# A change to a kernel

A Trainium2 kernel in Tile for eight cores. Each change is traced through the code before it is run; then its result is given, and at the end why.

## The inputs

From the reference program:

~~~python
kernel_name = 'mk_seq_postln_d1_jaxref_r8_ef3ef9'
_drawn_inputs = setup_float32
def setup_float32(seed: int=0):
    np.random.seed(seed)
    _w = jnp.asarray
    def _L0_attn_setup():
        import jax, jax.numpy as jnp
        import numpy as np
        HIDDEN = 512
        NHQ = 32
        NHKV = 8
        HEAD_DIM = HIDDEN // NHQ
        THETA = 10000.0
        def _rope(x, theta_base):
            b, h, s, d = x.shape
            inv_freq = 1.0 / theta_base ** (jnp.arange(0, d, 2, dtype=jnp.float32)[:d // 2] / d)
            freqs = jnp.arange(s, dtype=jnp.float32)[:, None] * inv_freq[None, :]
            cos = jnp.cos(freqs).astype(x.dtype)
            sin = jnp.sin(freqs).astype(x.dtype)
            x1, x2 = (x[..., :d // 2], x[..., d // 2:])
            return jnp.concatenate([x1 * cos - x2 * sin, x2 * cos + x1 * sin], axis=-1)
        key = jax.random.key(0)
        ks = jax.random.split(key, 5)
        std = 1.0 / np.sqrt(HIDDEN)
        x = jax.random.normal(ks[0], (2, 256, HIDDEN), dtype=jnp.float32)
        Wq = jax.random.normal(ks[1], (HIDDEN, HIDDEN), dtype=jnp.float32) * std
        Wk = jax.random.normal(ks[2], (HIDDEN, NHKV * HEAD_DIM), dtype=jnp.float32) * std
        Wv = jax.random.normal(ks[3], (HIDDEN, NHKV * HEAD_DIM), dtype=jnp.float32) * std
        Wo = jax.random.normal(ks[4], (HIDDEN, HIDDEN), dtype=jnp.float32) * std
        return {'x': x, 'Wq': Wq, 'Wk': Wk, 'Wv': Wv, 'Wo': Wo}
    _L0_attn_in = _L0_attn_setup()
    def _L0_ffn_setup():
        import jax, jax.numpy as jnp
        import numpy as np
        TOP_K = 2
        key = jax.random.key(0)
        k0, k1, k2 = jax.random.split(key, 3)
        B, S, D, H, E = (4, 256, 512, 512, 8)
        sc = 1.0 / np.sqrt(D).astype(np.float32)
        x = jax.random.normal(k0, (B, S, D), dtype=jnp.float32)
        W_gate = jax.random.normal(k1, (D, E), dtype=jnp.float32) * sc
        b_gate = jnp.zeros((E,), dtype=jnp.float32)
        W_e = jax.random.normal(k2, (E, D, H), dtype=jnp.float32) * sc
        b_e = jnp.zeros((E, H), dtype=jnp.float32)
        return {'x': x, 'W_gate': W_gate, 'b_gate': b_gate, 'W_e': W_e, 'b_e': b_e}
    _L0_ffn_in = _L0_ffn_setup()
    _d = {'L0_attn_x': _L0_attn_in['x'], 'L0_attn_Wq': _L0_attn_in['Wq'], 'L0_attn_Wk': _L0_attn_in['Wk'], 'L0_attn_Wv': _L0_attn_in['Wv'], 'L0_attn_Wo': _L0_attn_in['Wo'], 'L0_ffn_W_gate': _L0_ffn_in['W_gate'], 'L0_ffn_b_gate': _L0_ffn_in['b_gate'], 'L0_ffn_W_e': _L0_ffn_in['W_e'], 'L0_ffn_b_e': _L0_ffn_in['b_e']}
    _x0 = _d['L0_attn_x']
    _d['L0_attn_x'] = jax.random.normal(jax.random.fold_in(jax.random.key(0), 1), (2, 1024, 512), dtype=_x0.dtype)
    del _x0
    return _d
def setup_float32(seed=0):
    import zlib
    import numpy as np
    out = dict(_drawn_inputs(seed))
    spreads = {'L0_ffn_b_gate': (0.0, 0.1), 'L0_ffn_b_e': (0.0, 0.1)}
    factors = {}
    for name, (base, spread) in spreads.items():
        noise = np.random.default_rng([zlib.crc32(name.encode()), seed]).standard_normal(out[name].shape)
        drawn = base * np.exp(spread * noise) if base else spread * noise
        out[name] = jnp.asarray(drawn.astype(out[name].dtype))
    for name, factor in factors.items():
        out[name] = (out[name] * factor).astype(out[name].dtype)
    return out
def setup_inputs():
    return {k: jnp.asarray(v).astype(jnp.bfloat16) for k, v in setup_float32(0).items()}
~~~

## The kernel

This version passes the check below.

~~~python
from contextlib import ExitStack
import ml_dtypes
import numpy as np
import concourse.bass as bass
from concourse import mybir
from concourse.libnrt import PhysicalAddress, get_dma_mask_from_physical, logical_to_physical_core_id
BF = mybir.dt.bfloat16
F32 = mybir.dt.float32
F16 = mybir.dt.float16
ALU = mybir.AluOpType
ACTF = mybir.ActivationFunctionType
ENG = mybir.EngineType
AX = mybir.AxisListType
S, D, NH, NKV, HD, E = 1024, 512, 32, 8, 16, 8
P = 128
def input_shard_spec():
    return {"L0_attn_x": ("core_a", None, None)}
def _tables():
    inv = 1.0 / 10000.0 ** (np.arange(0, HD, 2, dtype=np.float32) / HD)
    fr = np.arange(S, dtype=np.float32)[:, None] * inv[None, :]
    cos, sin = np.cos(fr), np.sin(fr)
    cosf = np.concatenate([cos, cos], 1)
    sinf = np.concatenate([-sin, sin], 1)
    g = 32 * np.arange(4)[:, None, None] + np.arange(32)[None, None, :]
    tok = 4 * (128 * np.arange(2)[:, None, None, None] + g[None]) + np.arange(4)[None, None, :, None]
    kt = np.zeros((P, 2, 4, 4, 32), np.float32)
    for j in range(4):
        kt[32 * j:32 * j + 16] = np.moveaxis(cosf[tok], -1, 0)
        kt[32 * j + 16:32 * j + 32] = np.moveaxis(sinf[tok], -1, 0)
    qt = np.zeros((4, P, 2, 32), np.float32)
    for i in range(4):
        t = 4 * (128 * np.arange(2)[None, :] + np.arange(128)[:, None]) + i
        qt[i, :, :, :16] = cosf[t]
        qt[i, :, :, 16:] = sinf[t]
    m, j, r, g = np.ogrid[:64, :2, :4, :32]
    tm = np.stack([np.where(4 * (32 * j + g) + r <= 4 * m + i, 0.0, -1e30).reshape(64, 256) for i in range(4)])
    mk = np.zeros((4, P, 32), np.float32)
    for i in range(4):
        for r in range(4):
            for g in range(32):
                mk[i, 32 * r + g] = (4 * g + r <= 4 * np.arange(32) + i)
    return kt.reshape(P, 1024), qt.reshape(4, P, 64), mk, tm
def kernel(tc, ins, outs):
    nc = tc.nc
    x, out = ins["L0_attn_x"], outs[0]
    Wq, Wk, Wv, Wo = (ins["L0_attn_" + n] for n in ("Wq", "Wk", "Wv", "Wo"))
    Wg, bg, We, be = (ins["L0_ffn_" + n] for n in ("W_gate", "b_gate", "W_e", "b_e"))
    kt_np, qt_np, mk_np, tm_np = _tables()
    bfnp = ml_dtypes.bfloat16
    ktab_d = nc.inline_tensor(kt_np.astype(np.float16), name="ktab")
    qtab_d = nc.inline_tensor(qt_np.astype(np.float32), name="qtab")
    mask_d = nc.inline_tensor(mk_np.astype(bfnp), name="cmask")
    tmask_d = nc.inline_tensor(tm_np.astype(bfnp), name="tmaskd")
    id_np = np.concatenate([np.eye(P), np.tile(np.eye(64), (2, 1))], 1).astype(np.float32)
    id_d = nc.inline_tensor(id_np.astype(bfnp), name="ident")
    nbe_d = nc.dram_tensor("nbe_dram", [E, D], BF)
    pid = nc.partition_id()
    ii = pid & 3
    with ExitStack() as st:
        cst = st.enter_context(tc.sbuf_pool(name="cst", bufs=1))
        wk2 = st.enter_context(tc.sbuf_pool(name="wk2", bufs=2))
        ppool = st.enter_context(tc.sbuf_pool(name="pp", bufs=6))
        rpool = st.enter_context(tc.sbuf_pool(name="rp", bufs=6))
        psS = st.enter_context(tc.psum_pool(name="psS", bufs=2))
        psO = st.enter_context(tc.psum_pool(name="psO", bufs=1))
        psM = st.enter_context(tc.psum_pool(name="psM", bufs=3))
        idf = cst.tile([P, P + 64], BF, name="ident_sb")
        ident = idf[:, 0:P]
        fold = idf[:, P:P + 64]
        x_sb = [cst.tile([P, 4, D], BF, name=f"x_sb{t}") for t in range(2)]
        Wk_sb = cst.tile([P, 4, 128], BF, name="Wk_sb")
        Wv_sb = cst.tile([P, 4, 128], BF, name="Wv_sb")
        Wq_sb = cst.tile([P, 4, D], BF, name="Wq_sb")
        ktab = cst.tile([P, 2, 512], F16, name="ktab_sb")
        qtab = cst.tile([P, 2, 32], F32, name="qtab_sb")
        mask = cst.tile([P, 32], BF, name="mask_sb")
        xod = cst.tile([64, 4, D], BF, name="xod")
        ones = cst.tile([P, P], BF, name="ones")
        Wo_sb = cst.tile([P, 4, D], BF, name="Wo_sb")
        Wg_sb = cst.tile([P, 4, E], BF, name="Wg_sb")
        We_sb = cst.tile([P, E, 4, D], BF, name="We_sb")
        bgb = cst.tile([P, E], BF, name="bgb")
        bE = cst.tile([E, D], BF, name="bE")
        nbE = cst.tile([E, D], BF, name="nbE")
        nb2 = cst.tile([P, 4, D], BF, name="nb2")
        warm = cst.tile([P, 512], BF, name="warm")
        scr = cst.tile([P, 1], F32, name="scr")
        mhalf = cst.tile([P, 1], F32, name="mhalf")
        half = cst.tile([P, 1], F32, name="half")
        epsc = cst.tile([P, 1], F32, name="epsc")
        nc.vector.memset(warm[:], 0.0)
        nc.vector.memset(mhalf[:], -0.5)
        xv = x.rearrange("o (t p r) d -> (o t) p (r d)", t=2, p=P, r=4)
        nc.sync.dma_start(out=x_sb[0][:].rearrange("p r d -> p (r d)"), in_=xv[0])
        nc.scalar.dma_start(out=idf[:], in_=id_d[:, :])
        nc.scalar.dma_start(out=Wk_sb[:], in_=Wk.rearrange("(p k) n -> p k n", p=P))
        nc.sync.dma_start(out=Wq_sb[:], in_=Wq.rearrange("(p k) n -> p k n", p=P))
        nc.scalar.dma_start(out=ktab[:].rearrange("p t n -> p (t n)"), in_=ktab_d[:, :])
        nc.scalar.dma_start(out=Wv_sb[:], in_=Wv.rearrange("(p k) n -> p k n", p=P))
        nc.sync.dma_start(out=qtab[:].rearrange("p t n -> p (t n)"), in_=qtab_d[bass.ds(ii, 1), :, :].rearrange("o p n -> (o p) n"))
        nc.sync.dma_start(out=mask[:], in_=mask_d[bass.ds(ii, 1), :, :].rearrange("o p n -> (o p) n"))
        nc.sync.dma_start(out=Wo_sb[:], in_=Wo.rearrange("(p k) n -> p k n", p=P))
        nc.sync.dma_start(out=x_sb[1][:].rearrange("p r d -> p (r d)"), in_=xv[1])
        xov = x.rearrange("o (s p r) d -> p (o s) r d", s=4, p=64, r=4)
        xon = xov[:, :, bass.ds(ii, 1), :].rearrange("p s r d -> p s (r d)")
        nc.sync.dma_start(out=xod[0:64], in_=xon)
        nc.sync.dma_start(out=Wg_sb[:], in_=Wg.rearrange("(p k) n -> p k n", p=P))
        nc.sync.dma_start(out=bE[:], in_=be[:, :])
        nc.sync.dma_start(out=bgb[:], in_=bg.rearrange("(o e) -> o e", o=1).to_broadcast([P, E]))
        for e in range(E):
            nc.sync.dma_start(out=We_sb[:, e], in_=We[e].rearrange("(p k) n -> p k n", p=P))
        def warmup(n, wps=None):
            if wps is None:
                wps = psM.tile([P, 512], F32, name="wps", tag="m")[:]
            for i in range(n):
                nc.tensor.matmul(wps, lhsT=warm[:, 0:P], rhs=warm[:, 0:wps.free_size()], start=True, stop=True)
        Vaug = cst.tile([P, 8, 8, 32], BF, name="Vaug")
        WkE = cst.tile([P, 4, 8, 2, HD], BF, name="WkE")
        xT = [cst.tile([P, 4, 4, P], BF, name=f"xT{t}") for t in range(2)]
        KT = [cst.tile([P, 2, 4, P], BF, name=f"KT{t}") for t in range(2)]
        QT = [cst.tile([P, 2, 4, P], BF, name=f"QT{t}") for t in range(2)]
        WoC = cst.tile([P, 4, D], BF, name="WoC")
        mxd = cst.tile([P, 4, 64], BF, name="mxd")
        O_tok = [cst.tile([64, D], BF, name=f"O_tok{s}") for s in range(4)]
        wmean = cst.tile([P, 4], F32, name="wmean")
        pinv = cst.tile([P, 1], BF, name="pinv")
        ninv = cst.tile([P, 1], BF, name="ninv")
        xhl = cst.tile([P, 4], F32, name="xhl")
        wtree = cst.tile([P, 4, 512], F32, name="wtree")
        land = [cst.tile([64, 8, 2 if i == 0 else 1, D], BF, name=f"land{i}") for i in range(3)]
        groups = [list(range(8))]
        mine = cst.tile([1, 1], F32, name="mine")
        every = cst.tile([1, 8, 1], F32, name="every")
        good = cst.tile([1, 1], mybir.dt.int32, name="good")
        rcpA = cst.tile([64, 8, 16], F32, name="rcpA")
        nmask = cst.tile([P, 32], F32, name="nmask")
        tmask = cst.tile([64, 256], BF, name="tmask")
        shared = [l[:] for l in land]
        st_cc = st.enter_context(ExitStack())
        cc = st_cc.enter_context(tc.collective(replica_groups=groups, shared_outs=shared + [every[:]], sems=4))
        def x_tr(t, r, act):
            o = xT[t][:].rearrange("p k b (r g) -> p r k b g", r=4)
            ps = psM.tile([P, 4, P], BF, name="xps", tag="m")
            for k in range(4):
                nc.tensor.transpose(ps[:, k, :], x_sb[t][:, r, k::4], ident)
            eng = nc.scalar.copy if act else nc.vector.tensor_copy
            eng(out=o[:, r], in_=ps[:].rearrange("p k (b g) -> p k b g", b=4))
        qps, qab, qds = {}, {}, {}
        xqs_ = {}
        def xq_copy(t):
            xq = xqs_[t] = wk2.tile([P, 4, P], BF, name="xq")
            xqs = xT[t][:].rearrange("p k b (r g) -> p (k b) r g", r=4)[:, :, bass.ds(ii, 1), :]
            nc.vector.tensor_copy(out=xq[:].rearrange("p k (b g) -> p (k b) g", b=4), in_=xqs.rearrange("p c r g -> p c (r g)"))
        def q_proj(t):
            xq = xqs_[t]
            qps[t] = psM.tile([P, D], F32, name="qp", tag="m")
            for k in range(4):
                nc.tensor.matmul(qps[t][:], lhsT=xq[:, k], rhs=Wq_sb[:, k], start=k == 0, stop=k == 3)
        def q_rope(t, f):
            qa = wk2.tile([P, 16, HD], F32, name="qa")
            qb = wk2.tile([P, 16, HD], F32, name="qb")
            qd = qds[t, f] = wk2.tile([P, 4, 4, 2, HD], BF, name="qd")
            qpv = qps[t][:].rearrange("p (f h d) -> p f h d", f=2, h=16)[:, f]
            cosb = qtab[:, t, 0:16].unsqueeze(1).to_broadcast([P, 16, HD])
            s0 = qtab[:, t, 16:24].unsqueeze(1).to_broadcast([P, 16, 8])
            s1 = qtab[:, t, 24:32].unsqueeze(1).to_broadcast([P, 16, 8])
            nc.vector.tensor_tensor(out=qa[:], in0=qpv, in1=cosb, op=ALU.mult)
            nc.vector.tensor_tensor(out=qb[:, :, 0:8], in0=qpv[:, :, 8:16], in1=s0, op=ALU.mult)
            nc.vector.tensor_tensor(out=qb[:, :, 8:16], in0=qpv[:, :, 0:8], in1=s1, op=ALU.mult)
            nc.vector.tensor_tensor(out=qd[:, :, :, 0, :].rearrange("p q j d -> p j q d"),
                                    in0=qa[:].rearrange("p (j q) d -> p j q d", j=4),
                                    in1=qb[:].rearrange("p (j q) d -> p j q d", j=4), op=ALU.add)
            qdf = qd[:].rearrange("p q j c d -> p (q j) c d")
            nc.vector.tensor_copy(out=qdf[:, :, 1, :], in_=qdf[:, :, 0, :])
        def q_tr(t, f, act):
            qtp = psM.tile([P, 4, P], BF, name="qtp", tag="m")
            qdv = qds[t, f][:].rearrange("p q j c d -> p q (j c d)")
            for q in range(4):
                nc.tensor.transpose(qtp[:, q], qdv[:, q], ident)
            (nc.scalar.copy if act else nc.vector.tensor_copy)(out=QT[t][:, f], in_=qtp[:])
        def k_proj(t, hf):
            kp = psM.tile([P, 512], F32, name="kp", tag="m")
            for k in range(4):
                nc.tensor.matmul(kp[:], lhsT=WkE[:, k, 4 * hf:4 * hf + 4].rearrange("p g c d -> p (g c d)"),
                                 rhs=xT[t][:, k].rearrange("p r q -> p (r q)"), start=k == 0, stop=k == 3)
            nc.vector.tensor_tensor(out=KT[t][:, hf].rearrange("p r q -> p (r q)"), in0=kp[:], in1=ktab[:, t], op=ALU.mult)
        def v_proj(t, act=False):
            vp = psM.tile([P, 4, 128], F32, name="vp", tag="m")
            for jb in range(4):
                for k in range(4):
                    nc.tensor.matmul(vp[:, jb], lhsT=xT[t][:, k, jb], rhs=Wv_sb[:, k], start=k == 0, stop=k == 3)
            (nc.scalar.copy if act else nc.vector.tensor_copy)(out=Vaug[:, 4 * t:4 * t + 4, :, 0:16].rearrange("p j g d -> p (j g) d"),
                                  in_=vp[:].rearrange("p j (g d) -> p (j g) d", g=8))
        def wo_mean():
            src = Wo_sb[:]
            for i in range(9):
                n = 256 >> i
                nxt = wtree[:, :, 512 - 2 * n:512 - n]
                nc.gpsimd.tensor_tensor(out=nxt, in0=src[:, :, 0:n], in1=src[:, :, n:2 * n], op=ALU.add)
                src = nxt
            nc.gpsimd.tensor_scalar(out=wmean[:], in0=src.rearrange("p k o -> p (k o)"), scalar1=1.0 / D, scalar2=None, op0=ALU.mult)
        def wo_center(k):
            nc.gpsimd.tensor_tensor(out=WoC[:, k:k + 2], in0=Wo_sb[:, k:k + 2], in1=wmean[:, k:k + 2].unsqueeze(2).to_broadcast([P, 2, D]), op=ALU.subtract)
        def x_mean():
            mp = psM.tile([P, 4], F32, name="mp", tag="m")
            for s in range(4):
                for h in range(2):
                    for k in range(4):
                        nc.tensor.matmul(mp[64 * h:64 * h + 64, s:s + 1], lhsT=xqs_[s // 2][:, k, 64 * (s % 2):64 * (s % 2) + 64], rhs=ninv[:],
                                         start=k == 0, stop=k == 3)
            hi = wk2.tile([P, 4], BF, name="xhi")
            nc.vector.tensor_copy(out=hi[:], in_=mp[:])
            nc.vector.tensor_copy(out=xhl[0:64], in_=hi[0:64])
            nc.vector.tensor_tensor(out=xhl[64:128], in0=mp[64:128], in1=hi[64:128], op=ALU.subtract)
            nc.gpsimd.tensor_tensor(out=mxd[:], in0=fold.unsqueeze(1).to_broadcast([P, 4, 64]),
                                    in1=xhl[:].unsqueeze(2).to_broadcast([P, 4, 64]), op=ALU.mult)
        pts, OTt = {}, {}
        def diag_mask(eng, pt):
            pm = pt[:, :, :, 0:128].rearrange("p u q (b n) -> p (u q) b n", b=2)[:, :, :, 0:32]
            eng.tensor_tensor(out=pm, in0=pm, in1=mask[:].unsqueeze(1).unsqueeze(1).to_broadcast([P, 8, 2, 32]), op=ALU.mult)
        def scores(g, on_dve=False):
            s, hf, pr = g
            t, h = divmod(s, 2)
            q0 = 64 * h
            dgl = pr == s
            nB = 32 if dgl else 64
            w = 64 + nB
            sps = []
            for jp in range(2):
                sp = psS.tile([P, 2, 512], F32, name="sp", tag="s")
                spv = sp[:, :, 0:4 * w].rearrange("p u (q n) -> p u q n", q=4)
                sps.append(spv)
                for b in range(2):
                    j = 2 * pr + b
                    tk, jb = divmod(j, 4)
                    o0, n = (0, 64) if b == 0 else (64, nB)
                    for u in range(2):
                        jj = 2 * jp + u
                        nc.tensor.matmul(spv[:, u, :, o0:o0 + n], lhsT=KT[tk][32 * jj:32 * jj + 32, hf, jb],
                                         rhs=QT[t][32 * jj:32 * jj + 32, hf, :, q0 + 64 - n:q0 + 64], start=True, stop=True)
            pts[g] = []
            for jp in range(2):
                pt = ppool.tile([P, 2, 4, 128], BF, name="pt")
                nc.scalar.activation(out=pt[:, :, :, 0:w], in_=sps[jp], func=ACTF.Exp, scale=0.25)
                if dgl and not on_dve and jp == 0:
                    diag_mask(nc.gpsimd, pt)
                pts[g].append(pt)
        def pv(g):
            s, hf, pr = g
            nB = 32 if pr == s else 64
            if hf == 0 and pr == 0:
                OTt[s] = psO.tile([P, 2, 4, 64], F32, name="OTs")
            OT = OTt[s][:, hf]
            for b in range(2):
                j = 2 * pr + b
                o0, n = (0, 64) if b == 0 else (64, nB)
                for jj in range(4):
                    nc.tensor.matmul(OT[32 * jj:32 * jj + 32, :, 64 - n:64], lhsT=Vaug[:, j, 4 * hf + jj, :],
                                     rhs=pts[g][jj // 2][:, jj % 2, :, o0:o0 + n], start=j == 0, stop=j == 2 * s + 1)
        def o_fin(s, hf, act):
            ots = wk2.tile([P, 4, 64], BF, name="ots")
            (nc.scalar.copy if act else nc.vector.tensor_copy)(out=ots[:], in_=OTt[s][:, hf])
            def rest():
                otp = psM.tile([64, 4, 4, 32], BF, name="otp", tag="m")
                for q in range(4):
                    nc.tensor.transpose(otp[:, q].rearrange("p j c -> p (j c)"), ots[:, q], ident)
                rcp = rcpA[:, 2 * s + hf].rearrange("p (q j o) -> p q j o", q=4, o=1)
                nc.vector.reciprocal(out=rcp, in_=otp[:, :, :, 16:17])
                ov = O_tok[s][:].rearrange("p (f j q d) -> p f q j d", f=2, j=4, q=4)
                nc.vector.tensor_tensor(out=ov[:, hf], in0=otp[:, :, :, 0:16], in1=rcp.to_broadcast([64, 4, 4, 16]), op=ALU.mult)
            return rest
        def ffn(blk, tail):
            segs = (blk,)
            W = 64
            nz = E // 2
            outs_ = [slice(0, 64), slice(64, P)]
            y2 = land[0][:, 0, blk] if blk < 2 else land[blk - 1][:, 0, 0]
            v = {}
            def a():
                o2 = psM.tile([P, 4, W], BF, name="o2", tag="m")
                for i, s in enumerate(segs):
                    for k in range(4):
                        nc.tensor.transpose(o2[:, k, 64 * i:64 * i + 64], O_tok[s][:, k::4], ident[0:64, 0:64])
                v["OTn"] = wk2.tile([P, 4, W], BF, name="OTn")
                (nc.scalar.copy if tail else nc.vector.tensor_copy)(out=v["OTn"][:], in_=o2[:])
                v["sT"] = psM.tile([P, 4, W], F32, name="sT", tag="m")
            def wS():
                warmup(2, v["sT"][:].rearrange("p k w -> p (k w)"))
            def b():
                sT = v["sT"]
                for i, s in enumerate(segs):
                    cs = slice(64 * i, 64 * i + 64)
                    nc.tensor.matmul(sT[:, :, cs], lhsT=ones[:], rhs=mxd[:, s].unsqueeze(1).to_broadcast([P, 4, 64]), start=i == 0, stop=False)
                    for k in range(4):
                        nc.tensor.matmul(sT[:, k, cs], lhsT=xod[0:64, s, k::4], rhs=ident[0:64, 0:64], start=False, stop=False)
                for k in range(4):
                    for c in range(4):
                        nc.tensor.matmul(sT[:, k], lhsT=WoC[:, c, k::4], rhs=v["OTn"][:, c], start=False, stop=k == 3 and c == 3)
                xh = v["xh"] = wk2.tile([P, 2, 4, W], BF, name="xh")
                nc.vector.tensor_copy(out=xh[:, 0], in_=sT[:])
                v["sq"] = wk2.tile([P, 4, W], BF, name="sq")
                if tail:
                    nc.scalar.activation(out=v["sq"][:], in_=xh[:, 0], func=ACTF.Square)
                else:
                    nc.gpsimd.tensor_tensor(out=v["sq"][:], in0=xh[:, 0], in1=xh[:, 0], op=ALU.mult)
                nc.vector.tensor_tensor(out=xh[:, 1], in0=sT[:], in1=xh[:, 0], op=ALU.subtract)
            def gate():
                lp = v["lp"] = psM.tile([P, E + 1], F32, name="lp", tag="m")
                for k in range(4):
                    for hs in outs_:
                        nc.tensor.matmul(lp[hs, E:E + 1], lhsT=v["sq"][:, k], rhs=pinv[:], start=k == 0, stop=False)
                for a_ in range(2):
                    for k in range(4):
                        for hs in outs_:
                            nc.tensor.matmul(lp[hs, 0:E], lhsT=v["xh"][:, a_, k], rhs=Wg_sb[:, k], start=False, stop=a_ == 1 and k == 3)
                sd = v["sd"] = wk2.tile([P, 1], F32, name="sd")
                if tail:
                    nc.scalar.activation(out=sd[:], in_=lp[:, E:E + 1], func=ACTF.Sqrt, bias=epsc[:])
                else:
                    ve = wk2.tile([P, 1], F32, name="ve")
                    nc.vector.tensor_scalar(out=ve[:], in0=lp[:, E:E + 1], scalar1=1e-5, scalar2=None, op0=ALU.add)
                    nc.gpsimd.tensor_tensor(out=sd[:], in0=ve[:], in1=half[:], op=ALU.pow)
            def lg():
                lg = v["lg"] = wk2.tile([P, E], F32, name="lg")
                nc.vector.scalar_tensor_tensor(out=lg[:], in0=bgb[:], scalar=v["sd"][:], in1=v["lp"][:, 0:E], op0=ALU.mult, op1=ALU.add)
            def top2():
                lg = v["lg"]
                m8 = wk2.tile([P, 8], F32, name="m8")
                nc.vector.max(out=m8[:], in_=lg[:])
                nc.vector.memset(m8[:, 2:8], 3.0e38)
                lr = wk2.tile([P, E], F32, name="lr")
                nc.vector.match_replace(out=lr[:], in_to_replace=m8[:], in_values=lg[:], imm_value=-3.0e38)
                w = wk2.tile([P, E], F32, name="w")
                nc.vector.tensor_tensor(out=w[:], in0=lg[:], in1=lr[:], op=ALU.not_equal)
                v["wb"] = wk2.tile([W, E], BF, name="wb")
                nc.vector.tensor_scalar(out=v["wb"][:], in0=w[0:W], scalar1=v["sd"][0:W], scalar2=0.5, op0=ALU.mult, op1=ALU.mult)
                dg = v["dg"] = wk2.tile([P, nz, W], BF, name="dg")
                for h, hs in enumerate(outs_):
                    nc.gpsimd.tensor_tensor(out=dg[hs], in0=hfold[hs].unsqueeze(1).to_broadcast([64, 4, 64]),
                                            in1=w[hs, h::2].unsqueeze(2).to_broadcast([64, 4, 64]), op=ALU.mult)
            def z(p):
                if tail:
                    if p % 2 == 0:
                        v["zz", p // 2] = psS.tile([P, 2, D], F32, name="zz", tag="s")
                    zp = v["zz", p // 2][:, p % 2]
                else:
                    zp = psM.tile([P, D], F32, name="zp", tag="m")
                for k in range(4):
                    for h, hs in enumerate(outs_):
                        nc.tensor.matmul(zp[hs], lhsT=v["xh"][:, 0, k], rhs=We_sb[:, len(outs_) * p + h, k], start=k == 0, stop=k == 3)
                v["z", p] = zp if tail else zp[:]
            def r(p):
                v["r", p] = rpool.tile([P, D], BF, name="r")
                nc.vector.scalar_tensor_tensor(out=v["r", p][:], in0=nb2[:, p], scalar=v["sd"][:], in1=v["z", p],
                                               op0=ALU.mult, op1=ALU.max)
            def y(p):
                nc.tensor.matmul(v["yp"][:], lhsT=v["dg"][:, p], rhs=v["r", p][:], start=False, stop=p == nz - 1)
            def wbias():
                wtp = psM.tile([E, W], BF, name="wtp", tag="m")
                nc.tensor.transpose(wtp[:], v["wb"][:], ident[0:W, 0:W])
                wT = v["wT"] = wk2.tile([E, W], BF, name="wT")
                nc.vector.tensor_copy(out=wT[:], in_=wtp[:])
            def y0():
                yp = v["yp"] = psM.tile([W, D], F32, name="yp", tag="m")
                nc.tensor.matmul(yp[:], lhsT=v["wT"][:], rhs=bE[:], start=True, stop=False)
                for k in range(4):
                    nc.tensor.matmul(yp[:, k::4], lhsT=v["xh"][:, 0, k], rhs=ident, start=False, stop=False)
            def fin():
                yp = v["yp"]
                bs = wk2.tile([W, 6], F32, name="bs")
                mv = v["mv"] = wk2.tile([W, 2], F32, name="mv")
                v2 = wk2.tile([W, 1], F32, name="v2")
                rs = v["rs"] = wk2.tile([W, 1], F32, name="rs")
                if tail:
                    nc.vector.bn_stats(out=bs[:], in_=yp[:])
                    nc.vector.bn_aggr(out=mv[:], in_=bs[:])
                    nc.scalar.activation(out=v2[:], in_=mv[:, 1:2], func=ACTF.Sqrt, bias=v["e2"][0:W])
                    nc.vector.reciprocal(out=rs[:], in_=v2[:])
                else:
                    ysb = v["yp"] = wk2.tile([W, D], F32, name="ysb")
                    nc.scalar.copy(out=ysb[:], in_=yp[:])
            def fin1():
                mv = v["mv"]
                bs = wk2.tile([W, 6], F32, name="bs")
                nc.vector.bn_stats(out=bs[:], in_=v["yp"][:])
                nc.vector.bn_aggr(out=mv[:], in_=bs[:])
                e2()
                v2 = wk2.tile([W, 1], F32, name="v2")
                nc.vector.tensor_tensor(out=v2[:], in0=mv[:, 1:2], in1=v["e2"][0:W], op=ALU.add)
                nc.gpsimd.tensor_tensor(out=v["rs"][:], in0=v2[:], in1=mhalf[0:W], op=ALU.pow)
            def e2():
                v["e2"] = wk2.tile([P, 1], F32, name="e2")
                nc.vector.scalar_tensor_tensor(out=v["e2"][:], in0=v["sd"][:], scalar=1e-5, in1=v["sd"][:], op0=ALU.mult, op1=ALU.mult)
            def fin2():
                nc.vector.tensor_scalar(out=y2, in0=v["yp"][:], scalar1=v["mv"][:, 0:1], scalar2=v["rs"][:], op0=ALU.subtract, op1=ALU.mult)
            L = lambda f, *a_: (lambda: f(*a_))
            d = dict(e2=e2, lg=lg, wS=wS, a=a, b=b, gate=gate, top2=top2, wbias=wbias, y0=y0, fin=fin, fin1=fin1, fin2=fin2)
            for p in range(nz):
                d.update({f"z{p}": L(z, p), f"r{p}": L(r, p), f"c{p}": L(y, p)})
            return d
        ov = out.rearrange("b (c i) d -> b c i d", i=4)
        def send(k, cc, last):
            for arm in tc.SwitchCoreId([ENG.Pool, ENG.SP] + ([ENG.Activation] if last else []), n=128):
                rank = arm.logical % 8
                phys = [logical_to_physical_core_id(arm.logical - rank + r, arm.node_id_4) for r in range(8)]
                inc = sum(bin(get_dma_mask_from_physical(phys[r], phys[0])).count("1") for r in range(1, 8))
                if rank == 0:
                    cc.wait_entry_barrier(synchronizes=[land[k][:]])
                    cc.wait_inc(cc.sems[k], inc, acquire=[land[k][:]])
                    for b in range(2):
                        for u in range(land[k].shape[2]):
                            c0 = 64 * (k + 1) if k else 64 * u
                            (nc.scalar if last and b else nc.sync).dma_start(out=ov[b, c0:c0 + 64], in_=land[k][:, 4 * b:4 * b + 4, u])
                else:
                    dst = PhysicalAddress.from_phys(logical_to_physical_core_id(arm.logical - rank, arm.node_id_4))
                    cc.remote_dma(land[k][:, rank], land[k][:, 0], remote_sem=cc.sems[k], pid=dst.pnc, routing_id=dst.rid,
                                  dma_engine_mask=get_dma_mask_from_physical(arm.pa.phys, dst.phys))
        def flag():
            cl = wk2.tile([64, 8, 16], F32, name="cl")
            okb = wk2.tile([64, 8, 16], BF, name="okb")
            nc.vector.tensor_scalar(out=cl[:], in0=rcpA[:], scalar1=1e-30, scalar2=1e25, op0=ALU.max, op1=ALU.min)
            nc.vector.tensor_tensor(out=okb[:], in0=cl[:], in1=rcpA[:], op=ALU.is_equal)
            fps = psO.tile([1, 128], F32, name="OTs")
            nc.tensor.matmul(fps[:], lhsT=ones[0:64, 0:1], rhs=okb[:].rearrange("p a b -> p (a b)"), start=True, stop=True)
            nc.vector.tensor_reduce(out=mine[:], in_=fps[:], op=ALU.add, axis=AX.X)
            cc.remote_dma_broadcast_einops(every[:], mine[:], remote_sem=cc.sems[3], repeat="R p f -> S p R f")
        def spread():
            cc.wait_inc(cc.sems[3], 16, acquire=[every[:]])
            tot = wk2.tile([1, 1], F32, name="tot")
            nc.vector.tensor_reduce(out=tot[:], in_=every[:].rearrange("p a b -> p (a b)"), op=ALU.add, axis=AX.X)
            nc.vector.tensor_copy(out=good[:], in_=tot[:])
        def row_max(s, hf):
            t, h = divmod(s, 2)
            mx = wk2.tile([64, 4, 4, 1], F32, name="mx")
            for q in range(4):
                for jj in range(4):
                    hs = slice(32 * jj, 32 * jj + 32)
                    sp = psS.tile([64, 2, 512], F32, name="sp", tag="s")
                    nk = 2 * s + 2
                    for j in range(nk):
                        nc.tensor.matmul(sp[:, j // 4, 128 * (j % 4):128 * (j % 4) + 128], lhsT=QT[t][hs, hf, q, 64 * h:64 * h + 64],
                                         rhs=KT[j // 4][hs, hf, j % 4], start=True, stop=True)
                    spf = sp[:].rearrange("p a b -> p (a b)")
                    nc.vector.tensor_tensor(out=spf[:, 256 * s:256 * s + 256], in0=spf[:, 256 * s:256 * s + 256], in1=tmask[:], op=ALU.add)
                    nc.vector.tensor_reduce(out=mx[:, q, jj], in_=spf[:, 0:256 * s + 256], op=ALU.max, axis=AX.X)
            mt = wk2.tile([64, 4, 4, 32], BF, name="mt")
            nc.vector.memset(mt[:], 0.0)
            nc.vector.tensor_scalar(out=mx[:], in0=mx[:], scalar1=-1.0, scalar2=None, op0=ALU.mult)
            for c in range(3):
                nc.vector.tensor_copy(out=mt[:, :, :, c:c + 1], in_=mx[:])
                if c < 2:
                    nc.vector.tensor_tensor(out=mx[:], in0=mx[:], in1=mt[:, :, :, c:c + 1], op=ALU.subtract)
            mp = psM.tile([P, 4, 64], BF, name="mrp", tag="m")
            for q in range(4):
                nc.tensor.transpose(mp[:, q], mt[:, q].rearrange("p j c -> p (j c)"), ident[0:64, 0:64])
            mrows = wk2.tile([P, 4, 64], BF, name="mrows")
            nc.vector.tensor_copy(out=mrows[:], in_=mp[:])
            return mrows
        def safe_scores(g, mrows):
            s, hf, pr = g
            t, h = divmod(s, 2)
            q0 = 64 * h
            dgl = pr == s
            nB = 32 if dgl else 64
            pts[g] = []
            for jp in range(2):
                sp = psS.tile([P, 2, 512], F32, name="sp", tag="s")
                spv = sp[:].rearrange("p u (q n) -> p u q n", q=4)
                for u in range(2):
                    hs = slice(64 * jp + 32 * u, 64 * jp + 32 * u + 32)
                    for b in range(2):
                        tk, jb = divmod(2 * pr + b, 4)
                        o0, n = (0, 64) if b == 0 else (64, nB)
                        nc.tensor.matmul(spv[:, u, :, o0:o0 + n], lhsT=KT[tk][hs, hf, jb], rhs=QT[t][hs, hf, :, q0 + 64 - n:q0 + 64],
                                         start=b == 0, stop=False)
                        nc.tensor.matmul(spv[:, u, :, o0:o0 + n], lhsT=ones[hs], rhs=mrows[hs, :, 64 - n:64], start=False, stop=b == 1)
                    if dgl:
                        for b in range(2):
                            pm = spv[:, u, :, 64 * b:64 * b + 32]
                            nc.vector.tensor_tensor(out=pm, in0=pm, in1=nmask[:].unsqueeze(1).to_broadcast([P, 4, 32]), op=ALU.add)
                pt = ppool.tile([P, 2, 4, 128], BF, name="pt")
                for b in range(2):
                    cs = slice(64 * b, 64 * b + (64 if b == 0 else nB))
                    nc.scalar.activation(out=pt[:, :, :, cs], in_=spv[:, :, :, cs], func=ACTF.Exp, scale=0.25)
                pts[g].append(pt)
        def safe():
            nc.sync.dma_start(out=tmask[:], in_=tmask_d[bass.ds(ii, 1), :, :].rearrange("o p n -> (o p) n"))
            nc.vector.tensor_scalar(out=nmask[:], in0=mask[:], scalar1=1.0, scalar2=1e30, op0=ALU.subtract, op1=ALU.mult)
            with tc.collective(replica_groups=groups, shared_outs=shared, sems=3) as c2:
                for s in range(4):
                    for hf in range(2):
                        mrows = row_max(s, hf)
                        for pr in range(s + 1):
                            safe_scores((s, hf, pr), mrows)
                            pv((s, hf, pr))
                        o_fin(s, hf, True)()
                for k in range(4):
                    p = ffn(k, False)
                    for n in "a wS b gate lg top2 wbias y0 z0 r0 c0 z1 r1 c1 z2 r2 c2 z3 r3 c3 fin fin1 fin2".split():
                        p[n]()
                    if k:
                        send(k - 1, c2, False)
        def guard():
            v = nc.values_load(good[0:1, 0:1], min_val=0, max_val=65536)
            with tc.If(v != 65536):
                safe()
        hfold = cst.tile([P, 64], BF, name="hfold")
        grp = [(s, hf, pr) for s in range(4) for hf in range(2) for pr in range(s + 1)]
        F = [ffn(k, k == 3) for k in range(4)]
        plan = {}
        def pro(slot, *items):
            plan.setdefault(slot, []).extend([lambda f=f, a=a: f(*a) for f, *a in items])
        def ff(slot, k, names):
            plan.setdefault(slot, []).extend([F[k][n] for n in names.split()])
        pro("0a", (v_proj, 0, True), (x_tr, 1, 2, False), (x_tr, 1, 3, False), (xq_copy, 1), (wo_center, 0), (wo_center, 2), (warmup, 2))
        pro("0b", (q_proj, 1), (q_rope, 1, 0))
        pro("1a", (k_proj, 1, 0), (q_rope, 1, 1))
        pro("2a", (x_mean,), (q_tr, 1, 0, False), (warmup, 2))
        pro("3a", (k_proj, 1, 1), (q_tr, 1, 1, False))
        for slot, k, names in (
                ("2a", 0, "a"), ("3a", 0, "b"), ("4a", 0, "gate z0"), ("4b", 0, "lg r0 top2"), ("5a", 0, "z1 r1"),
                ("6a", 0, "wbias z2 r2"), ("6a", 1, "a"), ("7a", 0, "z3 r3"), ("7a", 1, "b"), ("8a", 0, "y0 c0 c1 c2 c3 fin"),
                ("9a", 1, "gate z0"), ("9b", 0, "fin1"), ("9b", 1, "lg r0 top2"), ("10b", 0, "fin2"), ("10a", 1, "z1 r1"), ("11a", 1, "wbias z2 r2"),
                ("12a", 1, "z3 r3"), ("12a", 2, "a"), ("13a", 1, "y0 c0 c1 c2 c3 fin"), ("13a", 2, "b"),
                ("14a", 2, "gate z0"), ("14b", 1, "fin1"), ("14b", 2, "lg r0 top2"), ("15b", 1, "fin2"), ("15a", 2, "z1 r1"), ("16a", 2, "wbias z2 r2"),
                ("17a", 2, "z3 r3"), ("18a", 2, "y0 c0 c1 c2 c3 fin")):
            ff(slot, k, names)
        pro("5a", (v_proj, 1, False))
        with tc.manual_schedule(engines={ENG.PE, ENG.Activation, ENG.DVE, ENG.Pool}):
            nc.scalar.activation(out=scr[:], in_=mhalf[:], func=ACTF.Exp)
            nc.gpsimd.memset(Vaug[:, :, :, 16:32], 1.0)
            nc.gpsimd.memset(ones[:], 1.0)
            nc.gpsimd.memset(half[:], 0.5)
            nc.gpsimd.memset(epsc[:], 1e-5)
            nc.gpsimd.memset(ninv[:], -1.0 / D)
            nc.gpsimd.memset(pinv[:], 1.0 / D)
            warmup(9)
            nc.gpsimd.tensor_scalar(out=hfold[:], in0=fold, scalar1=0.5, scalar2=None, op0=ALU.mult)
            wkv = Wk_sb[:].rearrange("p k (g d) -> p (k g) d", g=8)
            we_ = WkE[:].rearrange("p k g c d -> p (k g) c d")
            nc.gpsimd.tensor_copy(out=we_[:, :, 0, :], in_=wkv)
            nc.gpsimd.tensor_copy(out=we_[:, :, 1, 0:8], in_=wkv[:, :, 8:16])
            nc.gpsimd.tensor_copy(out=we_[:, :, 1, 8:16], in_=wkv[:, :, 0:8])
            wo_mean()
            for r in range(4):
                x_tr(0, r, r % 2 == 1)
            xq_copy(0)
            warmup(4)
            q_proj(0)
            q_rope(0, 0)
            k_proj(0, 0)
            warmup(2)
            q_tr(0, 0, True)
            warmup(2)
            scores(grp[0])
            q_rope(0, 1)
            k_proj(0, 1)
            x_tr(1, 0, True)
            x_tr(1, 1, True)
            q_tr(0, 1, False)
            nc.vector.tensor_scalar(out=nbE[:], in0=bE[:], scalar1=-1.0, scalar2=None, op0=ALU.mult)
            nc.sync.dma_start(out=nbe_d[:, :], in_=nbE[:])
            nbv = nbe_d[:, :].rearrange("(q h) n -> h q n", h=2)
            for h in range(2):
                nc.sync.dma_start(out=nb2[64 * h:64 * h + 64], in_=nbv[h:h + 1].to_broadcast([64, 4, D]))
            rest = []
            on_dve = (5, 15, 19)
            for i, g in enumerate(grp[:-1]):
                s, hf, pr = g
                scores(grp[i + 1], i + 1 in on_dve)
                if pr == s:
                    if i in on_dve:
                        diag_mask(nc.vector, pts[g][0])
                    diag_mask(nc.vector, pts[g][1])
                for f in plan.get(f"{i}x", []) + rest + plan.get(f"{i}a", []):
                    f()
                pv(g)
                rest = [o_fin(s, hf, True)] if pr == s else []
                for f in plan.get(f"{i}b", []):
                    f()
        def run(k, names):
            for n in names.split():
                F[k][n]()
        with tc.manual_schedule(engines={ENG.PE, ENG.Activation, ENG.DVE}):
            diag_mask(nc.vector, pts[grp[-1]][0])
            run(2, "fin1")
            send(0, cc, False)
            diag_mask(nc.vector, pts[grp[-1]][1])
            pv(grp[-1])
            rest = o_fin(3, 1, True)
            run(2, "fin2")
            nc.scalar.activation(out=scr[:], in_=epsc[:], func=ACTF.Sqrt)
            warmup(2)
            rest()
            flag()
            run(3, "a wS b z0 gate z1 lg r0 top2 e2 z2 r1")
            send(1, cc, False)
            run(3, "wbias r2 y0 z3 c0 c1 r3 c2 c3 fin fin2")
            send(2, cc, True)
            spread()
            st_cc.close()
        guard()
~~~

## The check

Each version is built for the chip and then run in the instruction-level simulator with its race detector on. The run must end, and the outputs must be finite and agree with the reference within bounds. A version can fail by a data race, a semaphore race, a deadlock, NaN or inf, wrong values, a read of memory that it has not written, or a refusal by the build. The simulator fills memory that was never written with NaN and refuses most reads of bytes that still belong to an earlier tile. Tile gives a tile its slot at its first write; tiles of one tag take their slots in the order in which the code first writes them, while other ready work may be reordered; a deadlock over slots is found when the kernel is built. The race detector takes semaphore waits and drains, with what follows from them, as order. Queue order serves between TensorE's matmuls and transposes, except in the row-tile case below; on another engine it does not order a compute instruction's write after an earlier compute instruction's read, whatever the distance. It also counts as data races, when nothing orders them, two engines on one PSUM bank and 32-partition quadrant, reads included; two matmuls from different row tiles of one tiling mode into one bank and quadrant; and two Pool instructions in which different Q7 cores both read or both write the same 16 partitions, the cores being counted from each operand's start partition. A wait on an engine's compute instruction covers its earlier compute instructions. Most reads of SBUF or PSUM bytes last written under another tensor's name are refused, padding included.

## Change 1, to the kernel above

~~~diff
--- before.py
+++ after.py
@@ -512,20 +512,23 @@
             plan.setdefault(slot, []).extend([lambda f=f, a=a: f(*a) for f, *a in items])
         def ff(slot, k, names):
             plan.setdefault(slot, []).extend([F[k][n] for n in names.split()])
-        pro("0a", (v_proj, 0, True), (x_tr, 1, 2, False), (x_tr, 1, 3, False), (xq_copy, 1), (wo_center, 0), (wo_center, 2), (warmup, 2))
-        pro("0b", (q_proj, 1), (q_rope, 1, 0))
-        pro("1a", (k_proj, 1, 0), (q_rope, 1, 1))
-        pro("2a", (x_mean,), (q_tr, 1, 0, False), (warmup, 2))
-        pro("3a", (k_proj, 1, 1), (q_tr, 1, 1, False))
+        pro("0a", (v_proj, 0, True), (x_tr, 1, 2, False), (x_tr, 1, 3, False), (xq_copy, 1), (wo_center, 0), (wo_center, 2), (warmup, 1))
+        pro("1a", (q_proj, 1), (q_rope, 1, 0), (warmup, 1))
+        pro("2a", (x_mean,), (q_rope, 1, 1), (warmup, 3))
+        ff("2a", 0, "a")
+        pro("3a", (q_tr, 1, 0, False))
         for slot, k, names in (
-                ("2a", 0, "a"), ("3a", 0, "b"), ("4a", 0, "gate z0"), ("4b", 0, "lg r0 top2"), ("5a", 0, "z1 r1"),
-                ("6a", 0, "wbias z2 r2"), ("6a", 1, "a"), ("7a", 0, "z3 r3"), ("7a", 1, "b"), ("8a", 0, "y0 c0 c1 c2 c3 fin"),
-                ("9a", 1, "gate z0"), ("9b", 0, "fin1"), ("9b", 1, "lg r0 top2"), ("10b", 0, "fin2"), ("10a", 1, "z1 r1"), ("11a", 1, "wbias z2 r2"),
-                ("12a", 1, "z3 r3"), ("12a", 2, "a"), ("13a", 1, "y0 c0 c1 c2 c3 fin"), ("13a", 2, "b"),
-                ("14a", 2, "gate z0"), ("14b", 1, "fin1"), ("14b", 2, "lg r0 top2"), ("15b", 1, "fin2"), ("15a", 2, "z1 r1"), ("16a", 2, "wbias z2 r2"),
-                ("17a", 2, "z3 r3"), ("18a", 2, "y0 c0 c1 c2 c3 fin")):
+                ("3a", 0, "b"), ("4a", 0, "z0 gate"), ("4b", 0, "lg r0 top2"), ("5a", 0, "z1 r1"),
+                ("6a", 1, "a"), ("7a", 0, "wbias z2 r2"), ("8a", 0, "z3 r3"), ("9a", 1, "b"), ("10a", 1, "z0 gate"), ("10b", 1, "lg r0 top2"),
+                ("11a", 0, "y0 c0 c1 c2 c3 fin"), ("11b", 0, "fin1"), ("12a", 1, "z1 r1"), ("12b", 0, "fin2"), ("12a", 2, "a"),
+                ("13a", 1, "wbias z2 r2"), ("13a", 2, "b"), ("14a", 1, "z3 r3"),
+                ("15a", 2, "z0 gate"), ("15b", 2, "lg r0 top2"), ("16a", 1, "y0 c0 c1 c2 c3 fin"), ("16b", 1, "fin1"),
+                ("17a", 2, "z1 r1"), ("17b", 1, "fin2"), ("18a", 2, "wbias z2 r2")):
             ff(slot, k, names)
-        pro("5a", (v_proj, 1, False))
+        pro("5a", (q_tr, 1, 1, False))
+        plan["6a"].insert(0, lambda: k_proj(1, 0))
+        pro("8a", (v_proj, 1, False))
+        pro("9a", (k_proj, 1, 1))
         with tc.manual_schedule(engines={ENG.PE, ENG.Activation, ENG.DVE, ENG.Pool}):
             nc.scalar.activation(out=scr[:], in_=mhalf[:], func=ACTF.Exp)
             nc.gpsimd.memset(Vaug[:, :, :, 16:32], 1.0)
@@ -564,7 +567,7 @@
             for h in range(2):
                 nc.sync.dma_start(out=nb2[64 * h:64 * h + 64], in_=nbv[h:h + 1].to_broadcast([64, 4, D]))
             rest = []
-            on_dve = (5, 15, 19)
+            on_dve = (5, 11, 15, 19)
             for i, g in enumerate(grp[:-1]):
                 s, hf, pr = g
                 scores(grp[i + 1], i + 1 in on_dve)
@@ -583,17 +586,25 @@
                 F[k][n]()
         with tc.manual_schedule(engines={ENG.PE, ENG.Activation, ENG.DVE}):
             diag_mask(nc.vector, pts[grp[-1]][0])
-            run(2, "fin1")
+            diag_mask(nc.vector, pts[grp[-1]][1])
             send(0, cc, False)
-            diag_mask(nc.vector, pts[grp[-1]][1])
+            run(2, "z3")
             pv(grp[-1])
+            run(2, "r3")
             rest = o_fin(3, 1, True)
+            nc.scalar.activation(out=scr[:], in_=epsc[:], func=ACTF.Sqrt)
+            run(2, "y0 c0 c1")
+            rest()
+            run(2, "c2")
+            run(3, "a")
+            flag()
+            run(2, "c3")
+            run(3, "wS")
+            run(3, "b")
+            run(2, "fin fin1")
+            run(3, "z0 gate z1 lg r0 top2 e2")
             run(2, "fin2")
-            nc.scalar.activation(out=scr[:], in_=epsc[:], func=ACTF.Sqrt)
-            warmup(2)
-            rest()
-            flag()
-            run(3, "a wS b z0 gate z1 lg r0 top2 e2 z2 r1")
+            run(3, "z2 r1")
             send(1, cc, False)
             run(3, "wbias r2 y0 z3 c0 c1 r3 c2 c3 fin fin2")
             send(2, cc, True)
~~~

### Trace

1. The diff, hunk by hunk.
 - Plan table: q_proj(1) and q_rope(1,0) go from 0b to 1a, q_rope(1,1) from 1a to 2a, q_tr(1,0) from 2a to 3a, q_tr(1,1) from 3a to 5a, k_proj(1,0) from 1a to 6a (front), k_proj(1,1) from 3a to 9a, v_proj(1) from 5a to 8a. Blocks 0 to 2 of the FFN are spread later. Block 2 leaves z3, r3, y0, c0–c3 and fin to the tail. Warmup counts change. Touched: psM tag "m" (3 banks), KT[1], QT[1], Vaug, wk2 tags (2 slots), rpool "r" (6 slots).
 - `on_dve` gains 11: a mask moves from Pool to Vector.
 - Tail: both masks come first, then send(0); the rest of block 2 is interleaved with rest(), flag and block 3; `warmup(2)` goes.

2. Group numbers: s=0 has 0,1; s=1 has 2..5; s=2 has 6..11; s=3 has 12..19. The loop issues scores(i+1), then rest and the "a" list, then pv(i), then "b".
 Is QT[1] ready? The first s=2 scores is grp[6], issued at i=5, with hf=0; q_tr(1,0) ran in 3a. hf=1 begins at grp[9], issued at i=8; q_tr(1,1) ran in 5a. Both are written first.

3. Is KT[1] ready? It needs j>=4, so pr>=2. The first is grp[8] (hf 0), issued at i=7, after k_proj(1,0) in 6a. For hf=1 the first is grp[11], issued at i=10, after k_proj(1,1) in 9a. `plan["6a"].insert(0, ...)` finds a list, since the ff loop already filled 6a for block 1.

4. Is Vaug for t=1 ready? The first pv with j=4,5 is pv(grp[8]) at i=8; v_proj(1) is in 8a, ahead of pv. Groups 6 and 7 read j=0..3 only.

5. O_tok: block 0's "a" in 2a follows the rest of group 1; block 1's in 6a follows the rest of group 5; block 2's in 12a follows the rest of group 11. The list is `plan x + rest + plan a`, so the rest comes first each time. x_mean (2a) fills mxd before "b" in 3a, and reads xqs_[1], copied in 0a.

6. qps[1] now lives from 1a to q_rope(1,1) in 2a. Can three "m" banks jam? In that span the others are wps, otp of group 1, mp, then wps and o2 after. At mp the live set is qp, otp, mp. wps must wait for one release. Vector's order is reciprocal, multiply, hi and xhl, q_rope(1,1); none of these waits on the wps matmul. They drain, so no cycle. qd holds (1,0) and (1,1), two slots, while (0,0) and (0,1) were transposed before the loop.

7. Block tiles that wait longer in "m". sT is named in "a" but takes its slot at the first matmul: in "b" for blocks 0 to 2, in wS for block 3. So sT of block 1 occupies nothing from 6a to 9a. In 4a zp and lp are both held until 4b; that is two banks, with pv on psO. Vector reads lp in `lg` and zp in r0. r0 needs sd, which Pool makes from lp. Everything is in program order.

8. The two-slot wk2 tags. xh: block 0 lives 3a to y0 in 11a, block 1 from 9a to 16a, block 2 from 13a. Block 2 takes block 0's slot after 11a. Block 3's "b" takes block 1's after 16a. sd: block 0 is last read by e2 in 11b, block 2 writes in 15a; block 1's last read is 16b, block 3's gate is later. dg: 4b to 11a, 10b to 16a, then 15b on. wT: 7a to 11a, 13a to 16a, then 18a on. wb, OTn, sq, ysb, mv and rs are shorter. No third live tile.

9. rpool: the r tiles in order are block 0 (1–4: 4b, 5a, 7a, 8a), block 1 (5–8: 10b, 12a, 13a, 14a), block 2 (9–12: 15b, 17a, 18a, tail). Number 7 at 13a needs number 1, read by c0 in 11a. Number 11 at 18a needs number 5, read in 16a. Block 3's r2 is number 15 and needs number 9, read by c0 of block 2 earlier. Six slots suffice.

10. on_dve 11: scores(grp[11], True) skips the Pool mask on pts[0]; at i=11 `if i in on_dve` runs it on Vector, then pts[1] follows. Each is masked once. Group 19 gets both masks before pv(grp[-1]).

11. Tail, "m" banks in order: zp (z3), yp of block 2, otp, o2, sT, lp. r3 releases zp; y0's wT exists from 18a. At sT's first write (wS) live tiles may be yp, otp and o2. otp leaves after Vector's multiply, o2 after Scalar's OTn copy; neither depends on sT. Then lp joins yp and sT. yp leaves when Scalar copies ysb, queued after Square and before sd's Sqrt; Square needs only xh, and c3 precedes wS on TensorE. No cycle.

12. Does splitting block 2's accumulation by other matmuls damage it? The Trainium skill's PSUM page says that a first_mm clear covers the output's own bank and quadrants. otp, o2 and fps sit in other banks than yp, so c2 and c3 still add to c0 and c1.

13. flag follows rest(), which writes the last rcpA part (index 7). fps takes the single psO slot after o_fin's Scalar copy of OTt[3]. Vector's reduce waits for the flag matmul, which needs okb and sits before c3. Nothing waits backwards.

14. send(0) reads land[0], filled by fin2 in 12b and 17b. Pool now carries block 2's `pow` after send(0). Could rank 0 stall there for ever? Its wait counts other cores' send(0), and these need nothing from rank 0 beyond the barrier on entry. The collective order send(0), flag, send(1), send(2), spread is kept. Block 2's fin2 writes land[1] before send(1).

15. Same-engine rewrites: qa and qb at 1a and 2a reuse slots whose last Vector read fed qd, which TensorE transposed; the rewriting engine has since waited on those transposes' output in q_tr's copies. e2, mv and bs are reused at a distance of two blocks with such round trips between. Pool operands keep their start partitions.

16. A wps bank has no reader. It is followed by otp (contraction 128) or, in 2a, possibly by o2, whose transposes contract 64 rows from partition 0. That adjacency of warmup and "a" existed in 2a already, and the warmup itself uses the full array, one row tile.

17. Weighed: no operand shape changes, every moved producer stays ahead of its reader, and no tag holds more than its slots. The riskiest new access is block 2's yp held across otp, o2 and sT; `nc.scalar.copy(out=ysb[:], in_=yp[:])` in fin, independent of lp, closes it. A pass is forecast, with some doubt left for send(0) and Pool.

Verdict before the run: it passes the check (chance of passing: 83 in 100).

### Result

The version passed the check.

## Why change 1 passed

A near version read memory that it had not written, or went out of bounds:

~~~text
concourse.bass_interp.WorkerFailure: Worker process crashed during simulation: 1 (exit code 1), 2 (exit code 1), 3 (exit code 1), 4 (exit code 1), 5 (exit code 1), 6 (exit code 1), 7 (exit code 1), 8 (exit code 1)
Worker 1 raised RuntimeError: Attempt to read data for sbuf tensor KT1_174 (id: 34) accessed memory that's uninitialized
(The other workers' errors are in this exception's `raised`, and on stderr.)
~~~

From that version to this one:

~~~diff
--- before.py
+++ after.py
@@ -520,12 +520,12 @@
         for slot, k, names in (
                 ("3a", 0, "b"), ("4a", 0, "z0 gate"), ("4b", 0, "lg r0 top2"), ("5a", 0, "z1 r1"),
-                ("6a", 0, "wbias z2 r2"), ("6a", 1, "a"), ("7a", 0, "z3 r3"), ("8a", 1, "b"), ("9a", 1, "z0 gate"), ("9b", 1, "lg r0 top2"),
-                ("10a", 0, "y0 c0 c1 c2 c3 fin"), ("10b", 0, "fin1"), ("11a", 1, "z1 r1"), ("11b", 0, "fin2"),
-                ("12a", 1, "wbias z2 r2"), ("12a", 2, "a"), ("13a", 1, "z3 r3"), ("13a", 2, "b"), ("14a", 1, "y0 c0 c1 c2 c3 fin"),
-                ("15a", 2, "z0 gate"), ("14b", 1, "fin1"), ("15b", 2, "lg r0 top2"), ("15b", 1, "fin2"),
-                ("16a", 2, "z1 r1"), ("17a", 2, "z2 r2"), ("18a", 2, "wbias")):
+                ("6a", 1, "a"), ("7a", 0, "wbias z2 r2"), ("8a", 0, "z3 r3"), ("9a", 1, "b"), ("10a", 1, "z0 gate"), ("10b", 1, "lg r0 top2"),
+                ("11a", 0, "y0 c0 c1 c2 c3 fin"), ("11b", 0, "fin1"), ("12a", 1, "z1 r1"), ("12b", 0, "fin2"), ("12a", 2, "a"),
+                ("13a", 1, "wbias z2 r2"), ("13a", 2, "b"), ("14a", 1, "z3 r3"),
+                ("15a", 2, "z0 gate"), ("15b", 2, "lg r0 top2"), ("16a", 1, "y0 c0 c1 c2 c3 fin"), ("16b", 1, "fin1"),
+                ("17a", 2, "z1 r1"), ("17b", 1, "fin2"), ("18a", 2, "wbias z2 r2")):
             ff(slot, k, names)
         pro("5a", (q_tr, 1, 1, False))
-        pro("7a", (k_proj, 1, 0))
+        plan["6a"].insert(0, lambda: k_proj(1, 0))
         pro("8a", (v_proj, 1, False))
         pro("9a", (k_proj, 1, 1))
@@ -568,5 +568,5 @@
                 nc.sync.dma_start(out=nb2[64 * h:64 * h + 64], in_=nbv[h:h + 1].to_broadcast([64, 4, D]))
             rest = []
-            on_dve = (5, 15, 19)
+            on_dve = (5, 11, 15, 19)
             for i, g in enumerate(grp[:-1]):
                 s, hf, pr = g
~~~

Each loop trip issues `scores(grp[i + 1], i + 1 in on_dve)` before its "a" list, so a producer of KT or QT in slot i comes too late for the scores of group i+1. The moved producer that the near version placed too late is `k_proj(1, 0)`, the only writer of `KT[1][:, 0]`.

Its first reader is grp[8], that is (2, 0, 2): j = 4 and 5, so `tk` = 1, read through `lhsT=KT[tk][32 * jj:32 * jj + 32, hf, jb]`. Those scores are issued at i = 7. `plan["6a"].insert(0, lambda: k_proj(1, 0))` puts the write in trip 6, ahead of them. The other half has the same one-trip margin: `k_proj` of (1, 1) in 9a, first read by grp[11] at i = 10.

The near version had `pro("7a", (k_proj, 1, 0))`. At i = 7 the scores of grp[8] came first and read the tile unwritten. The message names the tensor, KT1_174, and says uninitialized; it does not name the instruction, but in the printed issue order only grp[8]'s score matmuls read that tile unwritten. The rule comes from the code's issue order and from the checker, which refuses the score matmuls' reads of bytes never written.

On a chip. No chip run of this version is shown, and a pass in the simulator leaves that open.

The trace in hindsight. The forecast was right. Step 3 decided it: it placed `k_proj(1,0)` in 6a ahead of grp[8]'s scores at i = 7, exactly where the near version broke. Step 17 ranks block 2's yp as riskiest; the near version's run points to KT[1].

Step 15 is false in "waited on those transposes' output in q_tr's copies": `q_tr(0, 0, True)` copies on Scalar. Of those two copies only `q_tr(0, 1, False)` makes Vector wait, and that one wait also covers the earlier reads of qa and qb.

Step 7 is loose in "which Pool makes from lp": Vector first writes `ve` from lp, and Pool makes sd from `ve`.

Step 14 takes rank 0's count for a place where Pool can stall, which it is not. The doubt on send(0) and Pool is settled by the pass. `cc.wait_inc` here only declares a count and itself holds no engine; later accesses to `land[k]` on that core wait.

To carry over. When producers move between slots of a software-pipelined loop, place each one against the trip that issues its first reader: here scores run one group ahead and before the slot's list, so K for group n must be in slot n-2 or earlier.
